# A change to a kernel

A Trainium2 kernel in raw Bass. Each change is traced through the code before it is run; then its result is given, and at the end why.

## The inputs

From the reference program:

~~~python
kernel_name = 'mk_recurrent_d1_jaxref_r4_c70a21'
~~~

The reference program's inputs, by name, type and shape:

~~~text
L0_attn_x: float32 [4, 1024, 256]
L0_attn_W_q: float32 [256, 256]
L0_attn_W_k: float32 [256, 256]
L0_attn_W_v: float32 [256, 256]
L0_attn_W_o: float32 [256, 256]
L0_ffn_wqkv: float32 [2, 256, 1536]
L0_ffn_q_scale: float32 [2, 64]
L0_ffn_k_scale: float32 [2, 64]
L0_ffn_wo: float32 [2, 512, 256]
L0_ffn_ln_g: float32 [2, 256]
L0_ffn_ln_b: float32 [2, 256]
L0_ffn_w1: float32 [2, 256, 1364]
L0_ffn_b1: float32 [2, 1364]
L0_ffn_w2: float32 [2, 682, 256]
L0_ffn_b2: float32 [2, 256]
~~~

## The kernel

This version passes the check below. Parts that the changes do not touch are left out, as marked.

~~~python
import numpy as np
import concourse.bass as bass
from concourse import mybir
from contextlib import ExitStack
F32 = mybir.dt.float32
F32R = mybir.dt.float32r
BF16 = mybir.dt.bfloat16
ALU = mybir.AluOpType
ACT = mybir.ActivationFunctionType
AX = mybir.AxisListType
P = 128
D = 256
KD = D // P
BATCH, SEQ = 4, 1024
TOK = BATCH * SEQ
TILES = TOK // P
TPB = SEQ // P
# ... lines 18 to 21 left out
GH = 4
# ... lines 23 to 29 left out
LH, LD = 8, 64
INNER = LH * LD
KI = INNER // P
HID = 682
HC = 6
QK_SCALE = 8.0
NEG = -1e30
ONE = 1
BIG = 3e38
def stage_row(stage, tile):
# ... lines 40 to 44 left out
    return stage * ST_ROWS + t * P + t // TPB + 1
def phase_project(nc, K, x, X, QKP, VA, wqk, wv):
    with ExitStack() as c:
# ... lines 48 to 70 left out
        w_loaded, w_hi, w_split = sem("p1_w_loaded"), sem("p1_w_hi"), sem("p1_w_split")
# ... lines 72 to 93 left out
        def _(sp):
            sp.dma_start(xin[:, 0], x_t[0]).then_inc(x_loaded[0], 16)
            sp.dma_start(wst[:, :, 0:512], wqk.rearrange("(k p) n -> p k n", p=P)).then_inc(w_loaded, 16)
            sp.dma_start(wst[:, :, 512:768], wv.rearrange("(k p) n -> p k n", p=P)).then_inc(w_loaded, 16)
            sp.dma_start(xin[:, 1], x_t[1]).then_inc(x_loaded[1], 16)
            def store_xn(s, j, it):
                sp.wait_ge(xn_ready, ONE + s + 1)
                row = s * SUP * P + it + 1
                sp.dma_start(X[bass.ds(row, SUP * P), :].rearrange("(n p) d -> p n d", p=P),
# ... lines 103 to 122 left out
        def _(pool):
            pool.memset(vaug[:, :, :, :, CD + 1:VW], 0.0).then_inc(v_preset, 1)
            pool.memset(vaug[:, :, :, :, CD:CD + 1], 1.0).then_inc(v_preset, 1)
            pool.sem_inc(part2, CG)
            def rstd_of(s, j):
                pool.wait_ge(mv_ready, ONE + (s + 1) * SUP)
                pool.sem_inc(K.passed, 1)
# ... lines 130 to 132 left out
            def step(s, j, it, final):
                if not final:
                    rstd_of(s + 1, 1 - j)
                for g in range(CG):
                    pool.wait_ge(part1, ONE + s * CG + g + 1)
                    pool.tensor_tensor(parts[:, g, 2], rest[:, g], parts[:, g, 1],
                                       ALU.subtract).then_inc(part2, 1)
            steps(pool, lambda: rstd_of(0, 0), step, None)
        @block.scalar
        def _(act):
            act.wait_ge(w_loaded, ONE + 32)
            act.activation(whi[:, :, :], wst[:, :, :], ACT.Copy).then_inc(w_hi, 1)
            def hi_of(s, j):
                act.wait_ge(t_ready, ONE + s + 1)
                act.activation(thi[:, j], pT[:, :, :], ACT.Copy).then_inc(t_hi, 1)
            def step(s, j, it, final):
                for g in range(CG):
# ... lines 150 to 152 left out
                    act.activation(parts[:, g, 0], pQ[:, g], ACT.Copy).then_inc(part0, 1)
                    act.wait_ge(rest_ready, ONE + CG + u + 1)
                    act.activation(parts[:, g, 1], rest[:, g], ACT.Copy).then_inc(part1, 1)
# ... lines 156 to 159 left out
        def _(dve):
            start_at_one(dve, mine)
            dve.wait_ge(w_hi, ONE + 1)
            dve.tensor_tensor(wlo[:, :, :], wst[:, :, :], whi[:, :, :].bitcast(F32), ALU.subtract).then_inc(w_split, 1)
            dve.wait_ge(v_preset, ONE + 2)
            dve.sem_inc(rest_ready, CG)
            dve.sem_inc(v_copied, 2)
            def moments(s, j, it):
# ... lines 168 to 171 left out
                dve.sem_inc(K.passed, 1)
                for n in range(SUP):
                    dve.bn_aggr(mv[:, j, n], stt[:, j, n]).then_inc(mv_ready, 1)
            def normalise(s, j, it):
                dve.wait_ge(xn_stored[j], ONE + it * 16)
                dve.wait_ge(rstd_ready, ONE + s + 1)
                for n in range(SUP):
                    ins = dve.tensor_scalar(xn[:, j, n], xin[:, j, n], mv[:, j, n, 0:1], rstd[:, j, n:n + 1],
                                            ALU.subtract, ALU.mult)
                ins.then_inc(xn_ready, 1)
            def lo_of(s, j):
                dve.wait_ge(t_hi, ONE + s + 1)
                dve.tensor_tensor(tlo[:, j], pT[:, :, :], thi[:, j].bitcast(F32), ALU.subtract).then_inc(t_lo, 1)
            def first():
                moments(0, 0, 0)
                normalise(0, 0, 0)
                lo_of(0, 0)
            def step(s, j, it, final):
                if not final:
                    moments(s + 1, 1 - j, it + j)
                for g in range(CG):
                    if g == 2 and not final:
                        normalise(s + 1, 1 - j, it + j)
# ... lines 195 to 197 left out
                    dve.tensor_tensor(rest[:, g], pQ[:, g], parts[:, g, 0], ALU.subtract).then_inc(rest_ready, 1)
                if not final:
                    lo_of(s + 1, 1 - j)
# ... lines 201 to 208 left out
        def _(pe):
# ... lines 210 to 216 left out
            def first():
                transposes(0, 0)
                pe.wait_ge(w_split, ONE + 1)
            def step(s, j, it, final):
                pe.wait_ge(t_lo, ONE + s + 1)
                for g in range(CG):
                    pe.wait_ge(rest_ready, ONE + s * CG + g + 1)
                    ws = slice(g * P, (g + 1) * P)
                    terms = [(w, t, k) for k in range(KD) for w, t in ((whi, thi), (whi, tlo), (wlo, thi))]
                    for i, (w, t, k) in enumerate(terms):
# ... lines 227 to 230 left out
                for n in range(SUP):
# ... lines 232 to 234 left out
                    ts = slice(n * P, (n + 1) * P)
                    terms = [(t, w, k) for k in range(KD) for t, w in ((thi, whi), (thi, wlo), (tlo, whi))]
                    for i, (t, w, k) in enumerate(terms):
# ... lines 238 to 241 left out
def phase_causal(nc, K, QKP, VA, AO):
    ITERS = BATCH * CG
    RING = 3
    MAXJOBS = [(h, i, ch) for i in range(TPB - 1, -1, -1) for h in range(GH) for ch in range(1 + i // 4)]
# ... lines 246 to 249 left out
    STEPS = [(0, j) for j in range(TPB // 2)] + [(1, j) for j in range(TPB)]
# ... lines 251 to 258 left out
    def plan(started, more):
        at, chunk, index = [], NEARLY, NJ + NEARLY + (not started) - (0 if more else NEARLY)
        for k in range(NSTEP):
# ... lines 262 to 274 left out
            at.append([(index + i, *t) for i, t in enumerate(todo)])
            index += len(todo)
        return at, index
    def span(k):
        half, j = STEPS[k]
        q0 = max(half * HALF, j * P)
        return q0, (half + 1) * HALF - q0
    with ExitStack() as c:
# ... lines 283 to 290 left out
        va = sb("ca_va", [P, SLOTS, TPB, GH * VW], F32)
        mask_q = sb("ca_mask_q", [P, P], BF16)
        mask_k = sb("ca_mask_k", [P, P], BF16)
        mx = sb("ca_mx", [P, TPB, GH, 2], F32)
        nm = sb("ca_nm", [P, TPB, GH], F32)
        nms = sb("ca_nms", [P, TPB, 2, GH], BF16)
# ... lines 297 to 325 left out
        def _(pool):
# ... lines 327 to 330 left out
            pool.affine_select(out=mask_q[:, :], in_=mask_q[:, :], compare_op=ALU.is_ge, fill=NEG,
                               base=0, pattern=[[-1, P]], channel_multiplier=1).then_inc(made, 1)
            pool.affine_select(out=mask_k[:, :], in_=mask_k[:, :], compare_op=ALU.is_ge, fill=NEG,
                               base=0, pattern=[[1, P]], channel_multiplier=-1).then_inc(made, 1)
# ... lines 335 to 339 left out
        def _(sp):
            def load(n, u):
                b, g = n // CG, n % CG
                for r, (a, k) in enumerate(PAIRS):
                    rows = slice(r * CD, (r + 1) * CD)
                    src = QKP[n].rearrange("(z h d) c s -> z c d h s", z=2, h=GH)
                    sp.dma_start(qs[rows, u], src[0, a]).then_inc(loaded[u], 16)
                    sp.dma_start(ks[rows, u], src[1, k]).then_inc(loaded[u], 16)
                sp.dma_start(va[:, u], va_t[b, g]).then_inc(loaded[u], 16)
            def place_shift(u, jobs):
                sp.wait_ge(ring_free, ONE + RING + jobs)
                for part in range(2):
                    sp.dma_start(qs[SHIFT_ROW + part:SHIFT_ROW + part + 1, u, :, :],
                                 shift[part * GH:(part + 1) * GH, :]).then_inc(shifted[u], 16)
            def store(n, half, jobs):
                sp.wait_ge(ring_free, ONE + RING + jobs)
                sp.dma_start(ao_t[n // CG, half, n % CG], att[:, half].rearrange("p t h d -> p t (h d)"))\
                  .then_inc(att_stored[half], 16)
# ... lines 358 to 361 left out
            def step(n, u, it, started, more):
                at, _ = plan(started, more)
                for job, kind, half in sum(at, []):
                    if kind == "out":
                        store(n - half, half, n * RJ + job + 1)
                    elif kind == "shift":
                        place_shift((u + 1) % SLOTS, n * RJ + job + 1)
                    if kind == "out" and half == 1 and not (isinstance(n, int) and n - 1 + SLOTS >= ITERS):
# ... lines 370 to 372 left out
            for half in range(2):
                sp.wait_ge(att_stored[half], ONE + ITERS * 16)
        @block.tensor
        def _(pe):
# ... lines 377 to 392 left out
            def turn_shift(n, job):
                pe.wait_ge(split_done, ONE + n + 1)
                view = ring(*job)[0:2 * GH, :].bitcast(BF16)
                for i in range(TPB):
# ... lines 397 to 399 left out
            def scores(n, u, k, pairs=range(2)):
                half, j = STEPS[k]
                q0, w = span(k)
                for pair in pairs:
                    pe.wait_ge(p_ready, ONE + n * 2 * NSTEP + 2 * k + pair + 1)
                    for hh in range(2):
                        h = pair * 2 + hh
                        diag = j * P >= half * HALF
# ... lines 408 to 412 left out
            def weighted(n, u, k):
                half, j = STEPS[k]
                q0, w = span(k)
                o = q0 - half * HALF
                pe.wait_ge(p_ready, ONE + 2 + n * 2 * NSTEP + 2 * k + 2)
                if j == 0:
                    pe.wait_ge(ot_copied, ONE + n * 2 + half)
                last = j == (half + 1) * (TPB // 2) - 1
# ... lines 421 to 424 left out
            def turn_out(n, half, job):
                pe.wait_ge(ot_copied, ONE + n * 2 + half + 1)
                bank = ring(*job)
                for t in range(SUP):
                    ins = pe.transpose(bank[:, t * P:(t + 1) * P], ot[:, half, t * P:(t + 1) * P], K.ident[:, :])
# ... lines 430 to 470 left out
        def _(act):
            def step(n, u, it, started, more):
                for k in range(NSTEP):
# ... lines 474 to 481 left out
                    if k == TPB // 2:
                        copy_out(n, 0)
            def copy_out(n, half):
                act.wait_ge(pv_done, ONE + n * NSTEP + (TPB // 2, NSTEP)[half])
                act.activation(ot[:, half], pO[:, :], ACT.Copy).then_inc(ot_copied, 1)
            act.sem_inc(p_ready, 2)
# ... lines 488 to 490 left out
        def _(dve):
# ... lines 492 to 499 left out
            def split(n, jobs_before):
# ... lines 501 to 505 left out
                dve.tensor_tensor(nms[:, :, 1], nm[:, :, :], nms[:, :, 0], ALU.subtract).then_inc(split_done, 1)
# ... lines 507 to 510 left out
            def take_out(n, half, job):
# ... lines 512 to 514 left out
                dve.reciprocal(rec[:, half], v[:, :, :, CD]).then_inc(rec_done, 1)
                dve.wait_ge(rec_done, ONE + n * 2 + half + 1)
                dve.wait_ge(att_stored[half], ONE + n * 16)
                dve.tensor_tensor(att[:, half], v[:, :, :, 0:CD],
                                  rec[:, half, :, :, None].broadcast_to([P, SUP, GH, CD]),
                                  ALU.mult).then_inc(ring_free, 1)
# ... lines 521 to 542 left out
            dve.sem_inc(ring_free, RING)
            run(dve, first, step)
            take_out(ITERS - 1, 1, (NJ + 2, ITERS - 1))
def phase_window(nc, K, W, layer, X, wqkv, wo, q_scale, k_scale):
    NW = TILES
    (wo_st, wo_hi, wo_lo, scales, tab, xt, hs, thi, tlo, qk, sq, ss, ssc, rs,
     tc, tsn, rr, qkn, v, kt, qz, nmax, sums, rsum, pe_, pn, pt, oth, otl, x1, pX, pS) = W.tensors
    qkv_st, qkv_hi, qkv_lo = W.weights
    base, masks = K.base, K.masks
    S = W.sems
# ... lines 553 to 563 left out
    with nc.Block() as block:
        @block.sync
        def _(sp):
            def load(w, j, it):
                r0 = stage_row(2 * layer, w)
                sp.dma_start(xt[:, j], X[bass.ds(r0, P), :]).then_inc(S["x_loaded"][j], 16)
                sp.dma_start(hs[:, j], X[bass.ds(r0 - 1, P), P:D]).then_inc(S["x_loaded"][j], 16)
            load(0, 0, 0)
            for z in range(3):
                cols = slice(z * INNER, (z + 1) * INNER)
# ... lines 574 to 587 stand in the diff
                sp.wait_ge(S["x1_ready"], ONE + 2 + g0 + w + 1)
                sp.dma_start(X[bass.ds(stage_row(2 * layer + 1, w), P), :], x1[:, j % 2])\
                  .then_inc(S["x1_stored"][j % 2], 16)
                nxt = ahead(w, j, it, 4)
                if nxt:
                    load(*nxt)
            steps(sp, step)
            for i in range(2):
                sp.wait_ge(S["x1_stored"][i], ONE + (layer + 1) * (NW // 2) * 16)
            sp.sem_inc(K.passed, 1)
        @block.gpsimd
        def _(pool):
            def squares(w, j, it):
                pool.wait_ge(S["k_copied"], ONE + g0 + w + 1)
                pool.wait_ge(S["ss_ready"], ONE + g0 + w)
                pool.tensor_tensor(sq[:, :], qk[:, j % 2], qk[:, j % 2], ALU.mult).then_inc(S["sq_ready"], 1)
            def rotated(w, j, it):
                pool.wait_ge(S["added"], ONE + g0 + w)
                t = w % TPB
                for z in range(2):
                    src = qk[:, j % 2, z * INNER:(z + 1) * INNER].rearrange("p (h f d) -> p h f d", f=2, d=LD // 2)
                    dst = tsn[:, z * INNER:(z + 1) * INNER].rearrange("p (h f d) -> p h f d", f=2, d=LD // 2)
                    s = tab[:, t, 2 * z + 1].rearrange("p (f d) -> p f d", f=2)[:, None].broadcast_to([P, LH, 2, LD // 2])
                    pool.tensor_tensor(dst, src[:, :, ::-1, :], s, ALU.mult).then_inc(S["ts_ready"], 1)
                pool.wait_ge(S["ss_ready"], ONE + g0 + w + 1)
                pool.sem_inc(K.passed, 1)
                pool.tensor_scalar(ssc[:, :], ss[:, j % 2], 1e-24, None, ALU.max).then_inc(S["ssc_ready"], 1)
                pool.wait_ge(S["ssc_ready"], ONE + g0 + w + 1)
                pool.tensor_tensor(rs[:, j % 2], ssc[:, :], K.mhalf[:, :], ALU.pow).then_inc(S["rs_ready"], 1)
            def rope(nxt):
                if nxt:
                    squares(*nxt)
                    rotated(*nxt)
            pool.memset(qz[:, :, :], 0.0).then_inc(S["cleared"], 1)
# ... lines 622 to 639 stand in the diff
                   .then_inc(S["t_hi"], 1)
            def copy_q(w, j, it):
                act.wait_ge(S["q_ready"], ONE + g0 + w + 1)
                act.activation(qk[:, j % 2, 0:INNER], pX[:, 1], ACT.Copy).then_inc(S["q_copied"], 1)
            def copy_k(w, j, it):
                act.wait_ge(S["k_ready"], ONE + g0 + w + 1)
                act.activation(qk[:, j % 2, INNER:2 * INNER], pX[:, 2], ACT.Copy).then_inc(S["k_copied"], 1)
            def exps(w, j, it, hf):
                act.wait_ge(S["max_ready"], ONE + 2 * (g0 + w) + hf + 1)
                for h in range(4 * hf, 4 * hf + 4):
# ... lines 650 to 652 left out
            def copy_p(w, j, it, ch):
                act.wait_ge(S["pt_ready"], ONE + 4 * (g0 + w) + ch + 1)
                act.activation(pt[:, ch], pX[:, (0, 1, 3, 0)[ch]], ACT.Copy).then_inc(S["pt_even"], 1)
            def copy_out(w, j, it):
                act.wait_ge(S["ot_ready"], ONE + g0 + w + 1)
                act.activation(oth[:, :], pX[:, 2], ACT.Copy).then_inc(S["ot_hi"], 1)
            def copy_kt(w, j, it):
                act.wait_ge(S["kt_ready"], ONE + g0 + w + 1)
                act.activation(kt[:, :, j % 2], pX[:, 1].rearrange("p (c t) -> p c t", c=4), ACT.Copy)\
                   .then_inc(S["kt_copied"], 1)
            def copy_v(w, j, it):
                act.wait_ge(S["v_ready"], ONE + g0 + w + 1)
                act.activation(v[:, j], pX[:, 3], ACT.Copy).then_inc(S["v_copied"], 1)
            def copy_qz(w, j, it):
                act.wait_ge(S["qt_ready"], ONE + g0 + w + 1)
                for r in range(2):
                    rows = slice(r * LD, (r + 1) * LD)
                    ins = act.activation(qz[rows, r:LH:2, :], pX[rows, 3].rearrange("p (c t) -> p c t", c=4), ACT.Copy)
                ins.then_inc(S["qt_copied"], 1)
            act.wait_ge(S["cleared"], ONE + 3 * layer + 3)
            turned(0, 0, 0)
            for z in range(3):
# ... lines 675 to 683 stand in the diff
                if w == 0:
                    act.wait_ge(S["w_loaded"], ONE + (layer + 1) * 9 * 16)
                    act.activation(wo_hi[:, :, :], wo_st[:, :, :], ACT.Copy).then_inc(S["w_hi"], 1)
            copy_kt(0, 0, 0)
            copy_qz(0, 0, 0)
            turned(2, 2, 0)
            def step(w, j, it):
# ... lines 691 to 706 left out
                if a3:
                    turned(*a3)
            steps(act, step)
        @block.vector
        def _(dve):
            def split(i, lo, st, hi):
                dve.wait_ge(S["w_hi"], ONE + 4 * layer + i + 1)
                dve.tensor_tensor(lo, st, hi.bitcast(F32), ALU.subtract).then_inc(S["w_split"], 1)
            def lo_of(w, j, it):
                dve.wait_ge(S["t_hi"], ONE + g0 + w + 1)
                dve.tensor_tensor(tlo[:, j % 2], pX[:, 0, 0:D].rearrange("p (k t) -> p k t", k=KD),
                                  thi[:, j % 2].bitcast(F32), ALU.subtract).then_inc(S["t_lo"], 1)
            def cosines(w, j, it):
                dve.wait_ge(S["k_copied"], ONE + g0 + w + 1)
                dve.wait_ge(S["added"], ONE + g0 + w)
                t = w % TPB
                c = tab[:, t].rearrange("p (z f) d -> p z f d", z=2)[:, :, 0][:, :, None, :].broadcast_to([P, 2, LH, LD])
                dve.tensor_tensor(tc[:, :].rearrange("p (z h d) -> p z h d", z=2, h=LH),
                                  qk[:, j % 2].rearrange("p (z h d) -> p z h d", z=2, h=LH), c, ALU.mult)\
                   .then_inc(S["tc_ready"], 1)
            def sum_squares(w, j, it):
                dve.wait_ge(S["sq_ready"], ONE + g0 + w + 1)
                dve.wait_ge(S["ssc_ready"], ONE + g0 + w)
                dve.tensor_reduce(ss[:, j % 2], sq[:, :].rearrange("p (h d) -> p h d", d=LD), AX.X, ALU.add)\
# ... lines 731 to 736 left out
            def unit(w, j, it):
                dve.wait_ge(S["added"], ONE + g0 + w + 1)
                dve.wait_ge(S["rs_ready"], ONE + g0 + w + 1)
                dve.tensor_tensor(qkn[:, :].rearrange("p (h d) -> p h d", d=LD),
                                  rr[:, :].rearrange("p (h d) -> p h d", d=LD),
                                  rs[:, j % 2][:, :, None].broadcast_to([P, 2 * LH, LD]), ALU.mult)\
                   .then_inc(S["qkn_ready"], 1)
            def maxima(w, j, it, hf):
                dve.wait_ge(S["s_ready"], ONE + 2 * (g0 + w) + hf + 1)
                dve.tensor_reduce(nmax[:, 4 * hf:4 * hf + 4],
                                  pS[:, 2 * hf:2 * hf + 2].rearrange("p b h k -> p (b h) k"), AX.X, ALU.max,
                                  negate=True).then_inc(S["max_ready"], 1)
            def normalise(w, j, it, hf):
                dve.wait_ge(S["exp_done"], ONE + 2 + 2 * (g0 + w) + hf + 1)
                dve.reciprocal(rsum[:, 4 * hf:4 * hf + 4], sums[:, 4 * hf:4 * hf + 4]).then_inc(S["rsum_ready"], 1)
                dve.wait_ge(S["rsum_ready"], ONE + 2 * (g0 + w) + hf + 1)
                for h in range(4 * hf, 4 * hf + 4):
                    ins = dve.tensor_scalar(pn[:, h], pe_[:, h], rsum[:, h:h + 1], None, ALU.mult)
                ins.then_inc(S["pn_ready"], 1)
            def copy_p(w, j, it, ch):
                dve.wait_ge(S["pt_ready"], ONE + 4 * (g0 + w) + ch + 1)
                dve.tensor_copy(pt[:, ch], pX[:, (0, 1, 3, 0)[ch]]).then_inc(S["pt_odd"], 1)
            def lo_out(w, j, it):
                dve.wait_ge(S["ot_hi"], ONE + g0 + w + 1)
                dve.tensor_tensor(otl[:, :], pX[:, 2], oth[:, :].bitcast(F32), ALU.subtract).then_inc(S["ot_lo"], 1)
            def residual(w, j, it):
# ... lines 763 to 777 stand in the diff
                    split(3, wo_lo[:, :, :], wo_st[:, :, :], wo_hi[:, :, :])
                add(w, w, 0)
                if w == 0:
# ... lines 781 to 786 stand in the diff
                normalise(w, j, it, 0)
                if a1:
                    unit(*a1)
                normalise(w, j, it, 1)
                copy_p(w, j, it, 1)
                copy_p(w, j, it, 3)
                lo_out(w, j, it)
# ... lines 794 to 800 left out
                if a3:
                    lo_of(*a3)
# ... lines 803 to 808 left out
        def _(pe):
# ... lines 810 to 815 left out
            def project(w, j, it):
                pe.wait_ge(S["t_lo"], ONE + g0 + w + 1)
                for z in range(3):
# ... lines 819 to 827 left out
                    cols = slice(z * INNER, (z + 1) * INNER)
                    if isinstance(w, int) and w == 0:
                        pe.wait_ge(S["w_split"], ONE + 4 * layer + z + 1)
                    terms = [(t, m, k) for k in range(KD) for t, m in ((thi, qkv_hi), (thi, qkv_lo), (tlo, qkv_hi))]
                    for i, (t, m, k) in enumerate(terms):
# ... lines 833 to 842 left out
            def values(w, j, it, ch):
# ... lines 844 to 847 left out
                for s in range(2):
                    vj = j if s == j % 2 else (j - 1) % 4
                    for hh in range(2):
                        h, o = 2 * ch + hh, (2 * hh + s) * P
                        ins = pe.matmul(pX[hh * LD:(hh + 1) * LD, 2, ch * P:(ch + 1) * P], v[:, vj, h * LD:(h + 1) * LD],
# ... lines 853 to 890 left out
            def output(w, j, it):
                pe.wait_ge(S["ot_lo"], ONE + 2 + g0 + w + 1)
                terms = [(t, m, k) for k in range(KI) for t, m in ((oth, wo_hi), (oth, wo_lo), (otl, wo_hi))]
                for i, (t, m, k) in enumerate(terms):
# ... lines 895 to 903 left out
            def score(w, j, it, hf):
                if hf == 0:
                    pe.wait_ge(S["kt_copied"], ONE + 1 + g0 + w + 1)
                    pe.wait_ge(S["qt_copied"], ONE + 1 + g0 + w + 1)
                for b in (2 * hf, 2 * hf + 1):
                    for hh in range(2):
                        ins = pe.matmul(pS[:, b, hh], qz[:, 2 * b + hh, :], kt[:, b].rearrange("p s t -> p (s t)"),
                                        start=False, stop=hh == 1)
# ... lines 912 to 917 stand in the diff
            turn_k(0, 0, 0)
            turn_q(0, 0, 0)
            mask(0, 0, 0)
            score(0, 0, 0, 0)
            turn_h(2, 2, 0)
            score(0, 0, 0, 1)
# ... lines 924 to 938 left out
def phase_feed(nc, K, W, F, layer, X, ln_g, ln_b, w1, b1, w2, b2):
    NS = SUPERS
    N = SUP * P
    HA = HC * P
    TAIL = HID - (HC - 1) * P
    (w2_st, w2_hi, w2_lo, b1a, b1g, lng, lnb, b2t, hh, xr, stt, mv, ve, rstd, hn, hf, thi, tlo, gl, af,
     ahi, alo, xb, x2, pT, pH, pO) = F.tensors
    w1_st, w1_hi, w1_lo = W.weights
    S = F.sems
    g0 = layer * NS
    def steps(e, step):
        with e.Fori(0, NS // 2 - 2) as it:
            step(it * 2 + 1, 1, it)
            step(it * 2 + 2, 0, it + 1)
        step(NS - 3, 1, NS // 2 - 2)
        step(NS - 2, 0, NS // 2 - 1)
        step(NS - 1, 1, NS // 2 - 1)
# ... lines 956 to 961 stand in the diff
            def load(dst, src, columns=False, sem="w_loaded"):
                sp.dma_start(dst, src, allow_slow_non_contiguous=columns).then_inc(S[sem], 16)
            def row(stage, s):
                return stage * ST_ROWS + s * N + s * SUP // TPB + 1
            def load_h(s, j):
                r0 = row(2 * layer + 1, s)
# ... lines 968 to 972 left out
            load(w1_st[:, :, 0:HA], w1[layer][:, 0:HA].rearrange("(k p) n -> p k n", p=P), sem="w1_loaded")
            load(w1_st[:, :, HA:HA + HID], w1[layer][:, HID:2 * HID].rearrange("(k p) n -> p k n", p=P), sem="w1_loaded")
            load(lng[:, :], ln_g[layer].rearrange("(k p) -> p k", p=P), True, sem="ln_loaded")
            load(lnb[:, :], ln_b[layer].rearrange("(k p) -> p k", p=P), True, sem="ln_loaded")
            load(b2t[:, :], b2[layer][None, :].broadcast_to([P, D]))
            load(b1a[:, :], b1[layer][0:HA].rearrange("(c p) -> p c", p=P), True)
            sp.wait_ge(S["cleared"], ONE + 3 * layer + 3)
            load(w2_st[:, 0:HC - 1], w2[layer][0:(HC - 1) * P].rearrange("(c p) n -> p c n", p=P))
            load(w2_st[0:TAIL, HC - 1], w2[layer][(HC - 1) * P:HID])
            load(b1g[:, 0:HC - 1], b1[layer][HID:HID + (HC - 1) * P].rearrange("(c p) -> p c", p=P), True)
            load(b1g[0:TAIL, HC - 1:HC], b1[layer][HID + (HC - 1) * P:2 * HID].rearrange("(p c) -> p c", c=1), True)
            def load_x(s, j):
                sp.dma_start(xr[:, j], X[bass.ds(row(2 * layer + 1, s), N), :].rearrange("(n p) d -> p n d", p=P))\
                  .then_inc(S["x_loaded"][j], 16)
            def store(s, j):
                sp.wait_ge(S["x2_ready"], ONE + 2 + SUP * (g0 + s + 1))
                sp.dma_start(X[bass.ds(row(2 * layer + 2, s), N), :].rearrange("(n p) d -> p n d", p=P), x2[:, j])\
# ... lines 990 to 1006 left out
            sp.sem_inc(K.passed, 1)
        @block.gpsimd
        def _(pool):
            pool.memset(w1_st[:, :, HA + HID:2 * HA], 0.0).then_inc(S["cleared"], 1)
            pool.memset(w2_st[:, HC - 1], 0.0).then_inc(S["cleared"], 1)
            pool.memset(b1g[:, :], 0.0).then_inc(S["cleared"], 1)
            def rstd_of(s, j):
                pool.wait_ge(S["mv_ready"], ONE + (g0 + s + 1) * SUP)
                pool.sem_inc(K.passed, 1)
# ... lines 1016 to 1018 left out
            def add_b2(s, j, it):
                pool.wait_ge(S["x_loaded"][j], ONE + (layer * (NS // 2) + it + 1) * 16)
                pool.wait_ge(S["x2_ready"], ONE + 2 + SUP * (g0 + s))
                pool.tensor_tensor(xb[:, j], xr[:, j], b2t[:, None, :].broadcast_to([P, SUP, D]), ALU.add)\
                    .then_inc(S["xb_ready"], 1)
            def split(s, j, ch):
                u = (g0 + s) * HC + ch
                pool.wait_ge(S["act_ready"], ONE + 2 + u + 1)
                pool.sem_inc(K.passed, 1)
                pool.tensor_scalar(ahi[:, j, ch], af[:, ch % 2], 1.0, None, ALU.mult).then_inc(S["a_hi"], 1)
                pool.wait_ge(S["a_hi"], ONE + u + 1)
                pool.tensor_tensor(alo[:, j, ch], af[:, ch % 2], ahi[:, j, ch].bitcast(F32), ALU.subtract)\
# ... lines 1031 to 1033 left out
            def body(s, j, it):
                for ch in range(HC):
                    split(s, j, ch)
                    if ch == 1 and within(s, 2) is not None:
                        rstd_of(s + 2, j)
            body(0, 0, 0)
            def step(s, j, it):
                if within(s, 0) is not None:
                    body(s, j, it)
            def whole(s, j, it):
                add_b2(s - 1, 1 - j, it - 1 + j)
                step(s, j, it)
            steps(pool, whole)
        @block.scalar
# ... lines 1048 to 1054 stand in the diff
                for k in range(KD):
                    ins = act.activation(hf[:, k], pT[:, k], ACT.Identity, bias=lnb[:, k:k + 1], scale=lng[:, k:k + 1])
# ... lines 1057 to 1064 stand in the diff
                    act.activation(gl[:, ch % 2], pH[:, ch % 2, 1], ACT.Gelu, bias=b1g[:, ch:ch + 1])\
                       .then_inc(S["gelu_done"], 1)
            act.wait_ge(S["ln_loaded"], ONE + (layer + 1) * 2 * 16)
# ... lines 1068 to 1075 stand in the diff
                if within(s, 0) is not None:
                    gelus(s, j)
            steps(act, step)
        @block.vector
        def _(dve):
            def normalise(s, j, it):
                dve.wait_ge(S["h_loaded"][j], ONE + (layer * (NS // 2) + it + 1) * 32)
                for n in range(SUP):
                    dve.bn_stats(stt[:, j, n], hh[:, j, n]).then_inc(S["stats"], 1)
                dve.wait_ge(S["stats"], ONE + (g0 + s) * SUP + SUP)
                dve.sem_inc(K.passed, 1)
                for n in range(SUP):
                    dve.bn_aggr(mv[:, j, n], stt[:, j, n]).then_inc(S["mv_ready"], 1)
                dve.wait_ge(S["rstd_ready"], ONE + g0 + s + 1)
                for n in range(SUP):
                    ins = dve.tensor_scalar(hn[:, j, n], hh[:, j, n], mv[:, j, n, 0:1], rstd[:, j, n:n + 1],
                                            ALU.subtract, ALU.mult)
                ins.then_inc(S["hn_ready"], 1)
            def lo_of(s, j):
                dve.wait_ge(S["t_hi"], ONE + g0 + s + 1)
                dve.tensor_tensor(tlo[:, j], hf[:, :, :], thi[:, j].bitcast(F32), ALU.subtract).then_inc(S["t_lo"], 1)
            def gated(s, j, ch):
                u = (g0 + s) * HC + ch
                dve.wait_ge(S["gelu_done"], ONE + u + 1)
                dve.wait_ge(S["a_lo"], ONE + u)
                dve.scalar_tensor_tensor(af[:, ch % 2], pH[:, ch % 2, 0], b1a[:, ch:ch + 1], gl[:, ch % 2],
                                         ALU.add, ALU.mult).then_inc(S["act_ready"], 1)
            def residual(s, j, it):
                dve.wait_ge(S["xb_ready"], ONE + g0 + s + 1)
                dve.wait_ge(S["x2_stored"][j], ONE + (layer * (NS // 2) + it) * 16)
                for n in range(SUP):
                    dve.wait_ge(S["o_ready"], ONE + (g0 + s) * SUP + n + 1)
                    dve.tensor_tensor(x2[:, j, n], pO[:, n % 2, 0:D], xb[:, j, n], ALU.add).then_inc(S["x2_ready"], 1)
            def body(s, j, it):
                for ch in range(HC):
                    gated(s, j, ch)
# ... lines 1112 to 1127 stand in the diff
                if within(s, 0) is not None:
                    body(s, j, it)
                residual(s - 1, 1 - j, it - 1 + j)
            steps(dve, step)
        @block.tensor
        def _(pe):
            def turn(s, j):
                pe.wait_ge(S["hn_ready"], ONE + g0 + s + 1)
                pe.wait_ge(S["hf_ready"], ONE + KD * (g0 + s))
                for k in range(KD):
# ... lines 1138 to 1146 stand in the diff
                        cols = slice(half * HA + ch * P, half * HA + (ch + 1) * P)
                        terms = [(m, t, k) for k in range(KD) for m, t in ((w1_hi, thi), (w1_hi, tlo), (w1_lo, thi))]
                        for i, (m, t, k) in enumerate(terms):
                            ins = pe.matmul(pH[:, ch % 2, half], m[:, k, cols], t[:, j, k], start=i == 0,
                                            stop=i == len(terms) - 1)
                    ins.then_inc(S["g_ready"], 1)
            def down(s, j):
                for n in range(SUP):
                    pe.wait_ge(S["a_lo"], ONE + 1 + (g0 + s) * HC + HC)
                    pe.wait_ge(S["x2_ready"], ONE + (g0 + s) * SUP + n + 1)
                    ts = slice(n * P, (n + 1) * P)
                    terms = [(t, m, ch) for ch in range(HC) for t, m in ((ahi, w2_hi), (ahi, w2_lo), (alo, w2_hi))]
                    for i, (t, m, ch) in enumerate(terms):
                        ins = pe.matmul(pO[:, n % 2, 0:D], t[:, j, ch, ts], m[:, ch], start=i == 0,
# ... lines 1161 to 1170 stand in the diff
                    turn(s + 1, 1 - j)
                if within(s, 0) is not None:
                    up(s, j)
                down(s - 1, 1 - j)
            steps(pe, step)
def phase_output(nc, K, AO, X, x, wo, out):
    with ExitStack() as c:
# ... lines 1178 to 1196 left out
        w_loaded, w_hi, w_split = sem("p3_w_loaded"), sem("p3_w_hi"), sem("p3_w_split")
# ... lines 1198 to 1213 left out
        def _(sp):
# ... lines 1215 to 1223 left out
            sp.dma_start(wst[:, :, :], wo.rearrange("(k p) n -> p k n", p=P)).then_inc(w_loaded, 16)
# ... lines 1225 to 1243 left out
        def _(act):
            act.wait_ge(w_loaded, ONE + 16)
            act.activation(whi[:, :, :], wst[:, :, :], ACT.Copy).then_inc(w_hi, 1)
            def hi_of(s, j):
                act.wait_ge(t_ready, ONE + s + 1)
                act.activation(thi[:, j], pT[:, :, :], ACT.Copy).then_inc(t_hi, 1)
# ... lines 1250 to 1258 left out
        def _(dve):
            start_at_one(dve, mine)
            dve.wait_ge(w_hi, ONE + 1)
            dve.tensor_tensor(wlo[:, :, :], wst[:, :, :], whi[:, :, :].bitcast(F32), ALU.subtract).then_inc(w_split, 1)
            def lo_of(s, j):
                dve.wait_ge(t_hi, ONE + s + 1)
                dve.tensor_tensor(tlo[:, j], pT[:, :, :], thi[:, j].bitcast(F32), ALU.subtract).then_inc(t_lo, 1)
            lo_of(0, 0)
            dve.sem_inc(prod_ready, 2)
            def step(s, j, it, more):
                if more:
                    lo_of(s + 1, 1 - j)
                dve.wait_ge(gate_ready, ONE + s + 1)
                for v in range(2):
                    dve.wait_ge(o_ready, ONE + 2 * s + v + 1)
                    dve.tensor_tensor(prod[:, j, 2 * v:2 * v + 2], pO[:, v], gate[:, j, 2 * v:2 * v + 2],
                                      ALU.mult).then_inc(prod_ready, 1)
# ... lines 1276 to 1281 left out
        def _(pe):
            def turn(s, j, it):
                pe.wait_ge(a_loaded[j], ONE + (it + 1) * 16)
                pe.wait_ge(t_lo, ONE + s)
                for k in range(KD):
                    for n in range(SUP):
                        ins = pe.transpose(pT[:, k, n * P:(n + 1) * P], a[:, j, n, k * P:(k + 1) * P], K.ident[:, :])
                ins.then_inc(t_ready, 1)
            turn(0, 0, 0)
            pe.wait_ge(w_split, ONE + 1)
            def step(s, j, it, more):
                pe.wait_ge(t_lo, ONE + s + 1)
                for n in range(SUP):
                    v, o = n // 2, n % 2
                    if n == 1 and more:
                        turn(s + 1, 1 - j, it + j)
                    if o == 0:
                        pe.wait_ge(prod_ready, ONE + 2 * s + v + 1)
                    ts = slice(n * P, (n + 1) * P)
                    terms = [(t, w, k) for k in range(KD) for t, w in ((thi, whi), (thi, wlo), (tlo, whi))]
                    for i, (t, w, k) in enumerate(terms):
# ... lines 1303 to 1310 left out
def start_at_one(e, sems):
    for s in sems:
        for x in (s if isinstance(s, list) else [s]):
            e.sem_inc(x, ONE)
class Named:
    pass
def window_tensors(nc, c, W):
    sb = lambda n, s, d: c.enter_context(nc.sbuf_tensor("w_" + n, s, d))
    ps = lambda n, s, d: c.enter_context(nc.psum_tensor("w_" + n, s, d))
    W.tensors = (
        sb("wo_st", [P, KI, D], F32), sb("wo_hi", [P, KI, D], F32R), sb("wo_lo", [P, KI, D], F32R),
        sb("scales", [P, 4, LD], F32), sb("tab", [P, TPB, 4, LD], F32),
# ... lines 1323 to 1333 left out
def feed_tensors(nc, c, F):
# ... lines 1335 to 1337 left out
    F.tensors = (
        sb("w2_st", [P, HC, D], F32), sb("w2_hi", [P, HC, D], F32R), sb("w2_lo", [P, HC, D], F32R),
        sb("b1a", [P, HC], F32), sb("b1g", [P, HC], F32), sb("lng", [P, KD], F32), sb("lnb", [P, KD], F32),
        sb("b2t", [P, D], F32), sb("hh", [P, 2, SUP, D], F32), sb("xr", [P, 2, SUP, D], F32),
        sb("stt", [P, 2, SUP, 6], F32), sb("mv", [P, 2, SUP, 2], F32), sb("ve", [P, 2, SUP], F32),
        sb("rstd", [P, 2, SUP], F32), sb("hn", [P, 2, SUP, D], F32), sb("hf", [P, KD, N], F32),
        sb("thi", [P, 2, KD, N], F32R), sb("tlo", [P, 2, KD, N], F32R), sb("gl", [P, 2, N], F32),
        sb("af", [P, 2, N], F32), sb("ahi", [P, 2, HC, N], F32R), sb("alo", [P, 2, HC, N], F32R),
        sb("xb", [P, 2, SUP, D], F32), sb("x2", [P, 2, SUP, D], F32),
        ps("pT", [P, KD, N], F32), ps("pH", [P, 2, 2, N], F32), ps("pO", [P, 2, 512], F32))
def program(nc, x, wqk, wv, woc, wqkv, wo, q_scale, k_scale, ln_g, ln_b, w1, b1, w2, b2, tables, out):
    with ExitStack() as c:
        sb = lambda n, s, d: c.enter_context(nc.sbuf_tensor(n, s, d))
        X = nc.dram_tensor("X", [(2 * LAYERS + 1) * ST_ROWS, D], F32, kind="Internal").ap()
        QKP = nc.dram_tensor("QKP", [BATCH * CG, P, 3, SEQ], BF16, kind="Internal").ap()
        VA = nc.dram_tensor("VA", [TOK, CH * VW], F32, kind="Internal").ap()
        AO = nc.dram_tensor("AO", [TOK, D], F32, kind="Internal").ap()
        K = Named()
        K.passed = c.enter_context(nc.semaphore("passed"))
        K.ident = sb("ident", [P, P], F32)
        K.identb = sb("identb", [P, P], BF16)
        K.mhalf = sb("mhalf", [P, 2 * LH], F32)
        K.zeros = sb("zeros", [(2 * LAYERS + 1) * BATCH, D], F32)
        K.masks = sb("masks", [P, 3, 4 * P], BF16)
        K.base = sb("base", [P, TPB, 4, LD], F32)
        WS = semaphores(c, nc, "w_", (
            "w_loaded", "w_hi", "w_split", "cleared", "tab_ready", "x1_ready", "ss_ready", "k_copied", "sq_ready",
# ... lines 1365 to 1368 left out
        FS = semaphores(c, nc, "f_", (
            "w_loaded", "w1_loaded", "ln_loaded", "w_hi", "w_split", "cleared", "x2_ready", "hn_ready", "xb_ready", "mv_ready", "ve_ready",
            "rstd_ready", "act_ready", "a_hi", "a_lo", "t_ready", "t_hi", "t_lo", "hf_ready", "g_ready",
            "gelu_done", "stats", "o_ready"), {"h_loaded": 2, "x_loaded": 2, "x2_stored": 2})
        made = c.enter_context(nc.semaphore("made"))
        zeroed = c.enter_context(nc.semaphore("zeroed"))
        with nc.Block() as block:
            @block.gpsimd
            def _(pool):
# ... lines 1378 to 1384 left out
                for t in (K.ident, K.identb):
                    pool.affine_select(out=t[:, :], in_=t[:, :], compare_op=ALU.not_equal, fill=1.0,
                                       base=0, pattern=[[-1, P]], channel_multiplier=1).then_inc(made, 1)
                m = K.masks[:, :, :].rearrange("p m (h s t) -> p m h s t", h=2, s=2)
                for kind in range(3):
                    own = kind // 2
                    pool.affine_select(out=m[:, kind, :, own], in_=m[:, kind, :, own], compare_op=ALU.is_ge, fill=NEG,
                                       base=0, pattern=[[0, 2], [-1, P]], channel_multiplier=1).then_inc(made, 1)
                    prev = m[:, kind, :, 1 - own]
                    if kind:
                        pool.affine_select(out=prev, in_=prev, compare_op=ALU.is_ge, fill=NEG,
                                           base=0, pattern=[[0, 2], [1, P]], channel_multiplier=-1).then_inc(made, 1)
# ... lines 1397 to 1399 left out
            def _(dve):
                start_at_one(dve, WS.values())
                start_at_one(dve, FS.values())
                for sem, n in ((WS["kt_copied"], 1), (WS["exp_done"], 2), (WS["x1_ready"], 2), (WS["ot_lo"], 2), (WS["qt_copied"], 1),
                               (FS["act_ready"], 2), (FS["x2_ready"], 2), (FS["a_lo"], 1)):
                    dve.sem_inc(sem, n)
            @block.sync
            def _(sp):
                sp.dma_start(K.base[:, :, :, :], tables).then_inc(zeroed, 16)
# ... lines 1409 to 1413 left out
        with ExitStack() as c2:
            sb2 = lambda n, s, d: c2.enter_context(nc.sbuf_tensor(n, s, d))
            weights = (sb2("big_st", [P, KD, 2 * HC * P], F32), sb2("big_hi", [P, KD, 2 * HC * P], F32R),
                       sb2("big_lo", [P, KD, 2 * HC * P], F32R))
            W, F = Named(), Named()
            W.weights, W.sems, F.sems = weights, WS, FS
            with nc.Fori(0, LAYERS) as layer:
                with ExitStack() as cw:
                    window_tensors(nc, cw, W)
                    phase_window(nc, K, W, layer, X, wqkv, wo, q_scale, k_scale)
# ... lines 1424 to 1427 left out
def rotary_tables():
    f = np.float32
    half = np.arange(0, LD, 2, dtype=f)
    inv = (f(1) / f(10000) ** (half / f(LD))).astype(f)
    t = np.arange(SEQ, dtype=f)
    freqs = t[:, None] * inv[None, :]
    base = ((half + f(0.4 * LD)) / f(1.4 * LD)).astype(f)
    scale = base[None, :] ** ((t - SEQ // 2) / f(P // 2))[:, None]
# ... lines 1436 to 1439 left out
    return np.ascontiguousarray(out.reshape(TPB, P, 4, LD).transpose(1, 0, 2, 3).astype(f))
def kernel(**inputs):
# ... lines 1442 to 1445 left out
    arrays = {
# ... lines 1447 to 1450 left out
        **{n: g["L0_ffn_" + n] for n in ("wqkv", "wo", "q_scale", "k_scale", "ln_g", "ln_b", "w1", "b1", "w2", "b2")},
# ... lines 1452 to 1460 left out
~~~

## The check

Each version is built for the chip and then run in the instruction-level simulator with its race detector on. The run must end, and the outputs must be finite and agree with the reference within bounds. A version can fail by a data race, a semaphore race, a deadlock, NaN or inf, wrong values, a read of memory that it has not written, or a refusal by the build. The simulator fills memory that was never written with NaN and refuses most reads of bytes that still belong to an earlier tile. The race detector takes semaphore waits and drains, with what follows from them, as order. Queue order serves between TensorE's matmuls and transposes, except in the row-tile case below; on another engine it does not order a compute instruction's write after an earlier compute instruction's read, whatever the distance. It also counts as data races, when nothing orders them, two engines on one PSUM bank and 32-partition quadrant, reads included; two matmuls from different row tiles of one tiling mode into one bank and quadrant; and two Pool instructions in which different Q7 cores both read or both write the same 16 partitions, the cores being counted from each operand's start partition. A wait on an engine's compute instruction covers its earlier compute instructions. Most reads of SBUF or PSUM bytes last written under another tensor's name are refused, padding included.

## Change 1, to the kernel above

~~~diff
--- before.py
+++ after.py
@@ -574,14 +574,6 @@
                 sp.dma_start(qkv_st[:, :, cols], wqkv[layer][:, cols].rearrange("(k p) n -> p k n", p=P))\
                   .then_inc(S["qkv_loaded"][z], 16)
             load(1, 1, 0)
-            sp.dma_start(wo_st[:, :, :], wo[layer].rearrange("(k p) n -> p k n", p=P)).then_inc(S["w_loaded"], 16)
-            for i, src in enumerate((q_scale, k_scale)):
-                for r in range(2):
-                    row = src[layer]
-                    for hf in range(2):
-                        o = (hf ^ r) * (LD // 2)
-                        sp.dma_start(scales[:, 2 * i + r, hf * (LD // 2):(hf + 1) * (LD // 2)],
-                                     row[o:o + LD // 2][None, :].broadcast_to([P, LD // 2])).then_inc(S["w_loaded"], 16)
             for w in range(2, 4):
                 load(w, w, 0)
             def step(w, j, it):
@@ -622,18 +614,31 @@
             pool.memset(kt[:, :, 1], 0.0).then_inc(S["cleared"], 1)
             pool.memset(v[:, 3], 0.0).then_inc(S["cleared"], 1)
             pool.wait_ge(S["w_loaded"], ONE + (layer + 1) * 9 * 16)
-            pool.tensor_tensor(tab[:, :, :, :].rearrange("p t f d -> p t (f d)"),
-                               base[:, :, :, :].rearrange("p t f d -> p t (f d)"),
-                               scales[:, :, :].rearrange("p f d -> p (f d)")[:, None, :].broadcast_to([P, TPB, 4 * LD]),
-                               ALU.mult).then_inc(S["tab_ready"], 1)
-            pool.wait_ge(S["tab_ready"], ONE + layer + 1)
+            def table(t0, t1):
+                pool.tensor_tensor(tab[:, t0:t1].rearrange("p t f d -> p t (f d)"),
+                                   base[:, t0:t1].rearrange("p t f d -> p t (f d)"),
+                                   scales[:, :, :].rearrange("p f d -> p (f d)")[:, None, :]
+                                   .broadcast_to([P, t1 - t0, 4 * LD]), ALU.mult).then_inc(S["tab_ready"], 1)
+            table(0, 2)
+            pool.wait_ge(S["tab_ready"], ONE + 2 * layer + 1)
             rope((0, 0, 0))
             rope((1, 1, 0))
+            table(2, TPB)
+            pool.wait_ge(S["tab_ready"], ONE + 2 * layer + 2)
+            pool.sem_inc(K.passed, 1)
             def step(w, j, it):
                 rope(ahead(w, j, it, 2))
             steps(pool, step)
         @block.scalar
         def _(act):
+            for i, src in enumerate((q_scale, k_scale)):
+                for r in range(2):
+                    row = src[layer]
+                    for hf in range(2):
+                        o = (hf ^ r) * (LD // 2)
+                        act.dma_start(scales[:, 2 * i + r, hf * (LD // 2):(hf + 1) * (LD // 2)],
+                                     row[o:o + LD // 2][None, :].broadcast_to([P, LD // 2])).then_inc(S["w_loaded"], 16)
+            act.dma_start(wo_st[:, :, :], wo[layer].rearrange("(k p) n -> p k n", p=P)).then_inc(S["w_loaded"], 16)
             def turned(w, j, it):
                 act.wait_ge(S["t_ready"], ONE + g0 + w + 1)
                 act.activation(thi[:, j % 2], pX[:, 0, 0:D].rearrange("p (k t) -> p k t", k=KD), ACT.Copy)\
@@ -675,9 +680,9 @@
                 act.wait_ge(S["qkv_loaded"][z], ONE + (layer + 1) * 16)
                 act.activation(qkv_hi[:, :, z * INNER:(z + 1) * INNER], qkv_st[:, :, z * INNER:(z + 1) * INNER],
                                ACT.Copy).then_inc(S["w_hi"], 1)
+                if z == 0:
+                    turned(1, 1, 0)
             for w in range(2):
-                if w:
-                    turned(w, w, 0)
                 copy_q(w, w, 0)
                 copy_k(w, w, 0)
                 copy_v(w, w, 0)
@@ -763,15 +768,14 @@
                 dve.wait_ge(S["wo_ready"], ONE + g0 + w + 1)
                 dve.wait_ge(S["x1_stored"][j % 2], ONE + (layer * (NW // 2) + (w // 2)) * 16)
                 dve.tensor_tensor(x1[:, j % 2], pX[:, 0, 0:D], xt[:, j], ALU.add).then_inc(S["x1_ready"], 1)
-            dve.wait_ge(S["cleared"], ONE + 3 * layer + 3)
             lo_of(0, 0, 0)
             for z in range(3):
                 cols = slice(z * INNER, (z + 1) * INNER)
                 split(z, qkv_lo[:, :, cols], qkv_st[:, :, cols], qkv_hi[:, :, cols])
-            dve.wait_ge(S["tab_ready"], ONE + layer + 1)
+                if z == 0:
+                    lo_of(1, 1, 0)
+            dve.wait_ge(S["tab_ready"], ONE + 2 * layer + 1)
             for w in range(2):
-                if w:
-                    lo_of(w, w, 0)
                 cosines(w, w, 0)
                 sum_squares(w, w, 0)
                 if w == 0:
@@ -781,6 +785,7 @@
                     unit(0, 0, 0)
             maxima(0, 0, 0, 0)
             lo_of(2, 2, 0)
+            dve.wait_ge(S["tab_ready"], ONE + 2 * layer + 2)
             maxima(0, 0, 0, 1)
             def step(w, j, it):
                 a1, a2, a3 = (ahead(w, j, it, n) for n in (1, 2, 3))
@@ -912,6 +917,7 @@
                 ins.then_inc(S["s_ready"], 1)
             for w in range(2):
                 turn_h(w, w, 0)
+            for w in range(2):
                 project(w, w, 0)
             pe.wait_ge(S["cleared"], ONE + 3 * layer + 3)
             pe.wait_ge(S["w_split"], ONE + 4 * layer + 4)
@@ -956,6 +962,9 @@
         step(NS, 0, NS // 2)
     def within(s, n):
         return None if isinstance(s, int) and s + n >= NS else s + n
+    def chunks_of(w, part):
+        half = slice(part * HA // 2, (part + 1) * HA // 2)
+        return w[:, :, :].rearrange("p k (z c) -> p k z c", z=2)[:, :, :, half]
     with nc.Block() as block:
         @block.sync
         def _(sp):
@@ -1048,7 +1057,8 @@
         def _(act):
             act.wait_ge(S["w1_loaded"], ONE + (layer + 1) * 2 * 16)
             act.wait_ge(S["cleared"], ONE + 3 * layer + 3)
-            act.activation(w1_hi[:, :, :], w1_st[:, :, :], ACT.Copy).then_inc(S["w_hi"], 1)
+            for part in range(2):
+                act.activation(chunks_of(w1_hi, part), chunks_of(w1_st, part), ACT.Copy).then_inc(S["w_hi"], 1)
             def turned(s, j):
                 act.wait_ge(S["t_ready"], ONE + g0 + s + 1)
                 act.wait_ge(S["t_lo"], ONE + g0 + s)
@@ -1057,8 +1067,10 @@
                     ins.then_inc(S["hf_ready"], 1)
                 act.wait_ge(S["hf_ready"], ONE + KD * (g0 + s + 1))
                 act.activation(thi[:, j], hf[:, :, :], ACT.Copy).then_inc(S["t_hi"], 1)
-            def gelus(s, j):
+            def gelus(s, j, midway=lambda: None):
                 for ch in range(HC):
+                    if ch == HC // 2:
+                        midway()
                     u = (g0 + s) * HC + ch
                     act.wait_ge(S["g_ready"], ONE + u + 1)
                     act.wait_ge(S["act_ready"], ONE + u + 1)
@@ -1068,8 +1080,7 @@
             turned(0, 0)
             act.wait_ge(S["w_loaded"], ONE + (layer + 1) * 6 * 16)
             act.activation(w2_hi[:, :, :], w2_st[:, :, :], ACT.Copy).then_inc(S["w_hi"], 1)
-            turned(1, 1)
-            gelus(0, 0)
+            gelus(0, 0, lambda: turned(1, 1))
             def step(s, j, it):
                 if within(s, 1) is not None:
                     turned(s + 1, 1 - j)
@@ -1112,16 +1123,23 @@
                     if ch == 2 and within(s, 2) is not None:
                         normalise(s + 2, j, it + 1)
             normalise(0, 0, 0)
-            dve.wait_ge(S["w_hi"], ONE + 2 * layer + 1)
-            dve.tensor_tensor(w1_lo[:, :, :], w1_st[:, :, :], w1_hi[:, :, :].bitcast(F32), ALU.subtract)\
-               .then_inc(S["w_split"], 1)
-            lo_of(0, 0)
+            for part in range(2):
+                dve.wait_ge(S["w_hi"], ONE + 3 * layer + part + 1)
+                dve.tensor_tensor(chunks_of(w1_lo, part), chunks_of(w1_st, part), chunks_of(w1_hi, part).bitcast(F32),
+                                  ALU.subtract).then_inc(S["w_split"], 1)
+                if part == 0:
+                    lo_of(0, 0)
+            gated(0, 0, 0)
             normalise(1, 1, 0)
-            dve.wait_ge(S["w_hi"], ONE + 2 * layer + 2)
+            gated(0, 0, 1)
+            dve.wait_ge(S["w_hi"], ONE + 3 * layer + 3)
             dve.tensor_tensor(w2_lo[:, :, :], w2_st[:, :, :], w2_hi[:, :, :].bitcast(F32), ALU.subtract)\
                .then_inc(S["w_split"], 1)
-            lo_of(1, 1)
-            body(0, 0, 0)
+            for ch in range(2, HC):
+                gated(0, 0, ch)
+                if ch == HC // 2:
+                    lo_of(1, 1)
+                    normalise(2, 0, 1)
             def step(s, j, it):
                 if within(s, 1) is not None:
                     lo_of(s + 1, 1 - j)
@@ -1138,9 +1156,11 @@
                     for n in range(SUP):
                         ins = pe.transpose(pT[:, k, n * P:(n + 1) * P], hn[:, j, n, k * P:(k + 1) * P], K.ident[:, :])
                 ins.then_inc(S["t_ready"], 1)
-            def up(s, j):
+            def up(s, j, midway=lambda: None):
                 pe.wait_ge(S["t_lo"], ONE + g0 + s + 1)
                 for ch in range(HC):
+                    if ch == HC // 2:
+                        midway()
                     u = (g0 + s) * HC + ch
                     pe.wait_ge(S["act_ready"], ONE + u + 1)
                     for half in range(2):
@@ -1161,10 +1181,12 @@
                                         stop=i == len(terms) - 1)
                     ins.then_inc(S["o_ready"], 1)
             turn(0, 0)
-            pe.wait_ge(S["w_split"], ONE + 2 * layer + 1)
-            turn(1, 1)
-            up(0, 0)
-            pe.wait_ge(S["w_split"], ONE + 2 * layer + 2)
+            pe.wait_ge(S["w_split"], ONE + 3 * layer + 1)
+            def midway():
+                pe.wait_ge(S["w_split"], ONE + 3 * layer + 2)
+                turn(1, 1)
+            up(0, 0, midway)
+            pe.wait_ge(S["w_split"], ONE + 3 * layer + 3)
             pe.sem_inc(K.passed, 1)
             def step(s, j, it):
                 if within(s, 1) is not None:
~~~

### Trace

1. Hunks in order.
   - Window SP: the `wo_st` load and eight `scales` loads go away.
   - Window Pool: `tab` is built in two parts, slots 0-1 and 2-7, with two `tab_ready` increments per layer.
   - Window ACT: the nine loads are issued there. `turned(1, 1, 0)` moves behind the z == 0 weight copy.
   - Window DVE: the `cleared` wait goes, `lo_of(1, 1, 0)` moves behind split 0, and there are two `tab_ready` waits.
   - Window PE: `turn_h(0)`, `turn_h(1)`, then `project(0)`, `project(1)`.
   - Feed: `chunks_of` halves `w1_hi` and `w1_lo`. `w_hi` and `w_split` go to three per layer. `turned(1,1)`, `turn(1,1)`, `lo_of(1,1)` and the normalise calls move inside the first body.

2. Moved loads. The ACT loop makes 2*2*2 = 8 DMAs plus `wo_st`, so 9*16 = 144 per layer. Pool for `scales` and ACT for `wo_st` wait `ONE + (layer + 1) * 9 * 16`, the full total, which no partial mix can reach, and DVE's `split(3, ...)` reads `wo_st` behind ACT's `w_hi`. The Trainium skill's DMA page puts ACT on HWDGE for plain copies, and these do not cast. Each last dimension of the `scales` loads is 32 contiguous elements. Closed.

3. Table halves. Layer 0: `table(0, 2)` brings `tab_ready` to ONE+1, and Pool and DVE wait ONE+1 before slots 0 and 1. `table(2, TPB)` gives ONE+2. Pool waits for it before `rope` of window 2, and DVE before its `step`, where `cosines` of window 2 belongs. Layer 1 uses ONE+3 and ONE+4. Can the second increment meet the first wait? Pool itself waits for the first before issuing the second, so it cannot. Can it hang? `rope((1,1,0))` needs `ss_ready` for window 1, and DVE issues `sum_squares(1)` before its second wait. No hang. The two halves are disjoint bytes, and each Q7 core keeps to its own partitions.

4. Removed `cleared` wait on DVE. The memsets touch `qz`, `kt[:, :, 1]` and `v[:, 3]`. The printed DVE lines write and read none of these. ACT and PE keep their own waits. Closed.

5. Feed weight halves. HA = 768, so `half` is 0:384 and 384:768 in each of the two z blocks: part 0 holds chunks 0-2, part 1 chunks 3-5. ACT increments `w_hi` for part 0, part 1 and `w2_hi`, and DVE waits 3*layer+1, +2, +3. `w_split` runs the same way. PE waits +1 before chunk 0, +2 in `midway` before chunk 3, and +3 before any `down`. The columns `half * HA + ch * P` for ch = 0..2 lie inside part 0. The zeroed tail is covered by the `cleared` wait on ACT. Closed.

6. Does the new feed start hang? `gated(0,0,0)` needs `a_lo >= ONE + u`, met by the preload of one. `normalise(1)` follows. At ch == 1 Pool stops in `rstd_of(2)` after split 1, until DVE runs `normalise(2)`, now behind `gated(0,0,3)`. That gate has u = 3 and needs two real splits, 0 and 1, both issued before `rstd_of(2)`. It also needs gelu 3, which needs `turned(1,1)`, hence `turn(1,1)`, hence `hn_ready` of s = 1, already produced. `lo_of(1,1)` needs only `t_hi`, raised before gelu 3. `gated(4)` needs split 2, and by then `normalise(2)` has been issued. It fits exactly, with no cycle in printed lines. The left-out SP loads and initial `rstd_of` calls are not visible.

7. Feed overwrites. `turn(1,1)` waits `hf_ready >= ONE + KD*(g0+1)`, so both `pT` reads of s = 0 are over. `turned(1,1)` waits `t_lo >= ONE+g0+1` before writing `hf`. `normalise(2,0,1)` rewrites `hn[:, 0]`; `lo_of` has waited on ACT, which waited on the transposes. Closed. Later trips, such as s = 15, use the unchanged `step` order, so `turn(s + 1)` is still issued before `up(s)`.

8. Window PE order, the remaining place. `turned` reads `pX[:, 0, 0:D]` on ACT and `lo_of` reads the same bytes on DVE, so window transposes land in bank 0. Previously PE issued `turn_h(0)`, `project(0)`, `turn_h(1)`. `project(0)` opens with `pe.wait_ge(S["t_lo"], ONE + g0 + w + 1)`, so `lo_of(0)` had completed before bank 0 was rewritten. `t_lo` also implies `t_hi`, because `lo_of` waits for it. The new order puts `turn_h(1)` directly behind `turn_h(0)`, without that wait.

9. Does `turn_h` carry its own wait? Its body, lines 810 to 815, is left out. Six lines hold a def, the `x_loaded` wait, one more wait, a loop, a transpose and an increment. A clue to the extra wait is the preload `(WS["x1_ready"], 2)`. `residual` reads `pX[:, 0, 0:D]`, and the transposes run three windows ahead, so bank 0 for window w+3 is free once `x1_ready` reaches ONE+2+g0+w+1 = ONE+g0+(w+3). A wait of `x1_ready >= ONE + g0 + w` in `turn_h` matches that preload exactly. For window 1 it asks ONE+g0+1, while the semaphore already stands at ONE+g0+2. Such a wait holds nothing at the start, and the `t_lo` protection came from `project`. This is an inference from the preload and line count, not a printed fact.

10. Consequence under that reading. PE writes bank 0, all four quadrants, for window 1 as soon as `x_loaded[1]` is met, while ACT's `turned(0)` and DVE's `lo_of(0)` may still read window 0 there. The Trainium skill's PSUM page says two engines on one bank and quadrant at once collide, and PE queue order does not bind ACT or DVE. The other effects of the hunk are harmless: `project` writes banks 1 to 3 as read by the copies, and `thi` and `tlo` have two halves by `j % 2`.

11. Weighing. The table split, moved loads and feed prologue all trace clean, the tightest being `gated(0,0,3)` against `rstd_of(2)`, closed by the `a_lo` preload. The exposed place is `turn_h(1)` on bank 0 with the `t_lo` wait of `project(0)` no longer in front. If `turn_h` waits on `t_lo` itself, the version should pass; the preload evidence leans against that. The forecast is a data race in PSUM bank 0, with real doubt left by the unseen lines.

Verdict before the run: it fails with a data race (chance of passing: 42 in 100).

### Result

The version passed the check.

## Why change 1 passed

A near version failed with a data race:

~~~text
RaceCondition: Single-core race (core 0)
READ(w_tab) without proper synchronization with prior op WRITE(w_tab) which is Pool instruction #92, but this READ is only synchronized with Pool instructions through #91.
Prior Instruction I-6762 :  PL TensorTensor out=[dt.float32@w_tab_set+512:[[2048, 128], [1, 1536]]] in=[dt.float32@base_set+512:[[2048, 128], [1, 1536]], dt.float32@w_scales_set:[[256, 128], [0, 6], [1, 256]]] op=AluOpType.mult  update:S[w_tab_ready]++1
[cut]
~~~

From that version to this one:

~~~diff
--- before.py
+++ after.py
@@ -769,5 +769,4 @@
                 dve.wait_ge(S["x1_stored"][j % 2], ONE + (layer * (NW // 2) + (w // 2)) * 16)
                 dve.tensor_tensor(x1[:, j % 2], pX[:, 0, 0:D], xt[:, j], ALU.add).then_inc(S["x1_ready"], 1)
-            dve.wait_ge(S["cleared"], ONE + 3 * layer + 3)
             lo_of(0, 0, 0)
             for z in range(3):
@@ -787,4 +786,5 @@
             maxima(0, 0, 0, 0)
             lo_of(2, 2, 0)
+            dve.wait_ge(S["tab_ready"], ONE + 2 * layer + 2)
             maxima(0, 0, 0, 1)
             def step(w, j, it):
~~~

The easiest place to break was the split of `tab`. Pool writes slots 0-1, runs `rope` for windows 0 and 1, and only then runs `table(2, TPB)`. DVE's first wait, `ONE + 2 * layer + 1`, covers `table(0, 2)` only.

The near version had no second wait on DVE. Its message names Pool #92, the TensorTensor on `w_tab` at +512 with 1536 elements per partition. One slot is 4*64 = 256 elements, so this is `table(2, TPB)`: it starts at slot 2 and covers six slots. The read was ordered only through #91, likely the last instruction of `rope((1, 1, 0))`, reached through the `rs_ready` wait in `unit`. The reader is likely `cosines` of window 2. Its own waits, `k_copied` and `added`, do not depend on that table write.

The added `dve.wait_ge(S["tab_ready"], ONE + 2 * layer + 2)` stands before DVE's `step` and orders all later reads of slots 2-7. In the kernel before the change, one full-table write preceded `ONE + layer + 1`. The rule comes from the check's statement and the message: a cross-engine read needs a wait that covers the write. The removed `cleared` wait does not bear on this race, since it covers memsets of other tensors. That the second wait cannot hang follows from `sum_squares(1)` being issued before it.

On a chip. No chip run of this version is shown, and a pass in the simulator leaves that open.

The trace in hindsight. Steps 9 and 10 went wrong, and the forecast in step 11 with them; step 8 only reports the printed order, and that is true. From `(WS["x1_ready"], 2)` and a line count, step 9 built a `turn_h` with one useless wait and then treated `t_lo` as lost. A preload suits one semaphore's later use and cannot show that no other wait guards bank 0. The printed code pointed the other way: the sibling `turn` in `phase_output` has `pe.wait_ge(t_lo, ONE + s)`, and the feed `turn` waits `ONE + KD * (g0 + s)` on `hf_ready`. Each of these transposes is guarded against its previous readers inside its own helper. That made the same pattern in `turn_h` the more likely reading. The passing run reported no race there.

Step 7 names a trip "s = 15". `TOK // P` is 32 tiles, and `prod[:, j, 2 * v:2 * v + 2]` for two `v` gives SUP = 4, so the last real s is 7, and `steps` ends with a closing trip at s = NS = 8. Its conclusion stands. Step 3 found and closed the real hazard correctly, but the forecast gave it less weight than the guess.

To carry over. When one producer write is split in two with one semaphore increment each, check that every consumer engine, before its first read of the second part, waits for the second count or is ordered behind the second write by what follows from its other waits. A suspicion drawn from a semaphore's preload alone does not show that another guard is missing.
